# A change to a kernel

A Trainium2 kernel in Tile. Each change is traced through the code before it is run; then its result is given, and at the end why.

## The inputs

From the reference program:

~~~python
kernel_name = 'mk_sandwich_d1_jaxref_r4_343e3b'
_drawn_inputs = setup_inputs
def setup_inputs(seed: int=0):
    np.random.seed(seed)
    _w = jnp.asarray
    def _L0_attn_setup():
        import jax, jax.numpy as jnp
        import numpy as np
        H = 16
        G = 4
        THETA = 10000.0
        def _rope(x, cos, sin):
            x0 = x[..., ::2]
            x1 = x[..., 1::2]
            r0 = x0 * cos - x1 * sin
            r1 = x0 * sin + x1 * cos
            return jnp.stack([r0, r1], axis=-1).reshape(x.shape)
        key = jax.random.key(seed)
        ks = jax.random.split(key, 5)
        B, S, D = (2, 512, 256)
        return {'x': jax.random.normal(ks[0], (B, S, D), jnp.float32), 'Wq': jax.random.normal(ks[1], (D, D), jnp.float32) * 0.02, 'Wk': jax.random.normal(ks[2], (D, D // G), jnp.float32) * 0.02, 'Wv': jax.random.normal(ks[3], (D, D // G), jnp.float32) * 0.02, 'Wo': jax.random.normal(ks[4], (D, D), jnp.float32) * 0.02}
    _L0_attn_in = _L0_attn_setup()
    def _L0_ffn_setup():
        import jax, jax.numpy as jnp
        import numpy as np
        THRESH_FACTOR = 0.7
        def ternary_quantize(w):
            delta = THRESH_FACTOR * jnp.mean(jnp.abs(w))
            return jnp.where(w > delta, 1.0, jnp.where(w < -delta, -1.0, 0.0)).astype(w.dtype)
        key = jax.random.key(seed)
        k1, k2, k3 = jax.random.split(key, 3)
        B, S, D_IN, D_OUT = (8, 1024, 256, 256)
        inp = {'input': jax.random.normal(k1, (B, S, D_IN), dtype=jnp.float32), 'weight': jax.random.normal(k2, (D_OUT, D_IN), dtype=jnp.float32) * (1.0 / np.sqrt(D_IN)), 'alpha': jnp.ones((1,), dtype=jnp.float32), 'bias': jax.random.normal(k3, (D_OUT,), dtype=jnp.float32) * (1.0 / np.sqrt(D_IN))}
        return inp
    _L0_ffn_in = _L0_ffn_setup()
    _d = {'L0_attn_x': _L0_attn_in['x'], 'L0_attn_Wq': _L0_attn_in['Wq'], 'L0_attn_Wk': _L0_attn_in['Wk'], 'L0_attn_Wv': _L0_attn_in['Wv'], 'L0_attn_Wo': _L0_attn_in['Wo'], 'L0_ffn_weight': _L0_ffn_in['weight'], 'L0_ffn_alpha': _L0_ffn_in['alpha'], 'L0_ffn_bias': _L0_ffn_in['bias']}
    _x0 = _d['L0_attn_x']
    _d['L0_attn_x'] = jax.random.normal(jax.random.fold_in(jax.random.key(seed), 1), (8, 1024, 256), dtype=_x0.dtype)
    del _x0
    return _d
def setup_inputs(seed=0):
    import zlib
    import numpy as np
    out = dict(_drawn_inputs(seed))
    spreads = {}
    factors = {'L0_attn_Wq': 3.738, 'L0_attn_Wk': 3.697, 'L0_ffn_bias': 8.0}
    for name, (base, spread) in spreads.items():
        noise = np.random.default_rng([zlib.crc32(name.encode()), seed]).standard_normal(out[name].shape)
        drawn = base * np.exp(spread * noise) if base else spread * noise
        out[name] = jnp.asarray(drawn.astype(out[name].dtype))
    for name, factor in factors.items():
        out[name] = (out[name] * factor).astype(out[name].dtype)
    return out
~~~

## The kernel

This version passes the check below.

~~~python
from contextlib import ExitStack
import concourse.bass as bass
import concourse.tile as tile
from concourse import mybir
from concourse.masks import make_identity
from concourse._compat import with_exitstack
F32 = mybir.dt.float32
F32R = mybir.dt.float32r
AF = mybir.ActivationFunctionType
ALU = mybir.AluOpType
AX = mybir.AxisListType
PSUM = bass.MemoryType.PSUM
DRAM = bass.MemoryType.DRAM
P = 128
H = 16
HKV = 4
G = H // HKV
HD = 16
UT = 4
UQ = UT * P
EPS = 1e-5
THRESH_FACTOR = 0.7
@with_exitstack
def kernel_body(
    ctx: ExitStack,
    tc: tile.TileContext,
    x: bass.AP,
    w_q: bass.AP,
    w_k: bass.AP,
    w_v: bass.AP,
    w_o: bass.AP,
    ffn_w: bass.AP,
    alpha: bass.AP,
    bias: bass.AP,
    cos_q: bass.AP,
    sin_q: bass.AP,
    cos_k: bass.AP,
    sin_k: bass.AP,
    cos_kt: bass.AP,
    sin_kt: bass.AP,
    out: bass.AP,
):
    nc = tc.nc
    B, S, D = x.shape
    DK = HKV * HD
    ROT = D + DK
    QKV = ROT + DK
    ND = D // P
    NK = S // P
    UPB = S // UQ
    NU = B * UPB
    NROW = 3 * HD
    SPU = G * NK
    NSTEP = NU * SPU
    LEAD, START = 11, 10
    const = ctx.enter_context(tc.tile_pool(name="const", bufs=1))
    xp = ctx.enter_context(tc.tile_pool(name="xp", bufs=2))
    small = ctx.enter_context(tc.tile_pool(name="small", bufs=4))
    work = ctx.enter_context(tc.tile_pool(name="work", bufs=2))
    qkp = ctx.enter_context(tc.tile_pool(name="qkp", bufs=1))
    ep = ctx.enter_context(tc.tile_pool(name="ep", bufs=4))
    avp = ctx.enter_context(tc.tile_pool(name="avp", bufs=5))
    tailp = ctx.enter_context(tc.tile_pool(name="tailp", bufs=1))
    dram = ctx.enter_context(tc.tile_pool(name="dram", bufs=3, space=DRAM))
    ps_mx = ctx.enter_context(tc.tile_pool(name="ps_mx", bufs=2, space=PSUM))
    ps_e = ctx.enter_context(tc.tile_pool(name="ps_e", bufs=3, space=PSUM))
    ps_av = ctx.enter_context(tc.tile_pool(name="ps_av", bufs=1, space=PSUM))
    def load_x(u, tag, bufs):
        b, half = divmod(u, UPB)
        t = xp.tile([P, UT, D], F32, tag=tag, name=f"{tag}_{u}", bufs=bufs)
        src = x[b, half * UQ : (half + 1) * UQ, :].rearrange("(t p) d -> p t d", p=P)
        for ts in (slice(0, 2), slice(2, 4)) if u == 0 else (slice(0, 4),):
            nc.sync.dma_start(out=t[:, ts, :], in_=src[:, ts, :])
        return t
    x_sb = {0: load_x(0, "x", 2)}
    ident = const.tile([P, P], F32, name="ident")
    make_identity(nc, ident)
    mhalf = const.tile([P, 2], F32, name="mhalf")
    nc.gpsimd.memset(mhalf, -0.5)
    fill = const.tile([32, 2, P], F32, name="fill")
    for i, value in enumerate((0.0, -1.0)):
        nc.gpsimd.memset(fill[:, i, :], value)
    ident_r = const.tile([P, P], F32R, name="ident_r")
    nc.scalar.copy(ident_r, ident)
    wqkv = tailp.tile([P, ND, QKV], F32, tag="hl0", name="wqkv")
    for src, lo, n in ((w_q, 0, D), (w_k, D, DK), (w_v, ROT, DK)):
        nc.sync.dma_start(
            out=wqkv[:, :, lo : lo + n], in_=src.rearrange("(c p) n -> p c n", p=P)
        )
    cos_q_sb, sin_q_sb = (const.tile([P, S], F32, name=f"{n}_q_sb") for n in ("cos", "sin"))
    cos_k_sb = const.tile([P, NK, DK // 2], F32, name="cos_k_sb")
    sin_k_sb = const.tile([P, NK, DK], F32, name="sin_k_sb")
    nc.sync.dma_start(out=cos_k_sb, in_=cos_k)
    nc.sync.dma_start(out=sin_k_sb, in_=sin_k)
    fill_d = dram.tile([2, 32 * P], F32, tag="fill", name="fill_d", bufs=1)
    for half in range(UPB):
        tok = slice(half * UQ, (half + 1) * UQ)
        nc.sync.dma_start(out=cos_q_sb[:, tok], in_=cos_q[:, tok])
        nc.sync.dma_start(out=sin_q_sb[:, tok], in_=sin_q[:, tok])
        if half == 0:
            nc.sync.dma_start(out=fill_d.rearrange("i (p c) -> p i c", p=32), in_=fill)
            x_sb[1] = load_x(1, "x", 2)
    cos_kt_sb, sin_kt_sb = (const.tile([P, UPB, P], F32, name=f"{n}_kt_sb") for n in ("cos", "sin"))
    nc.sync.dma_start(out=cos_kt_sb, in_=cos_kt)
    nc.sync.dma_start(out=sin_kt_sb, in_=sin_kt)
    bias_bc = const.tile([P, D], F32, name="bias_bc")
    nc.sync.dma_start(out=bias_bc, in_=bias.partition_broadcast(P))
    alpha_bc = const.tile([P, 1], F32, name="alpha_bc")
    nc.sync.dma_start(out=alpha_bc, in_=alpha.partition_broadcast(P))
    k_st, v_aug, q_st = [], [], []
    for i in range(2):
        q_st.append(const.tile([P, G, 2, UQ], F32R, name=f"q_st{i}"))
    for i in range(3):
        k_st.append(const.tile([P, 2, S], F32R, name=f"k_st{i}"))
        v_aug.append(const.tile([P, NK, HKV, 32], F32, name=f"v_aug{i}"))
    def fill_rows(st, value, lo, n):
        width = st.shape[1] * st.shape[2] * (st.shape[3] if len(st.shape) > 3 else 1)
        for a in range(2):
            dst = st[64 * a + lo : 64 * a + lo + n].bitcast(F32)
            nc.sync.dma_start(
                out=dst.rearrange("p j c t -> p (j c t)" if len(st.shape) > 3 else "p c t -> p (c t)"),
                in_=fill_d[value : value + 1, 0:width].to_broadcast([n, width]),
            )
    def fill_constant_parts(i):
        if i > 0:
            fill_rows(k_st[i], 1, NROW, 64 - NROW)
        nc.gpsimd.memset(v_aug[i], 1.0)
    def split_hi(eng, hi, src):
        if eng is nc.gpsimd:
            eng.tensor_scalar(hi, src, 1.0, 0.0, ALU.mult, ALU.add)
        else:
            nc.scalar.copy(hi, src)
    def split_lo(eng, lo, src, hi):
        eng.tensor_tensor(lo, src, hi.bitcast(F32), ALU.subtract)
    def split(eng, hi, lo, src, hi_eng=None):
        split_hi(hi_eng or eng, hi, src)
        split_lo(eng, lo, src, hi)
    def parts_of(w, name):
        return [const.tile(list(w.shape), F32R, name=name + l) for l in "hl"]
    def by_pairs(w):
        return w[:, :, :D].rearrange("p c (m e) -> p c e m", e=2)
    def by_place(w):
        return w[:, :, :D].rearrange("p c (e m) -> p c e m", e=2)
    spare = [1]
    def psum(shape, name, dtype=F32):
        if spare[0]:
            spare[0] += 1
            if spare[0] % 5 < 2:
                return ps_mx.tile(shape, dtype, tag="sm", name=name)
        return ps_e.tile(shape, dtype, tag="se", name=name)
    wt = const.tile([P, ND, D], F32R, name="wt")
    ffn = {}
    def measure():
        ffn["ones"] = work.tile([P, P], F32, tag="qt", name="ones")
        nc.gpsimd.memset(ffn["ones"], 1.0)
        ffn["w"] = tailp.tile([P, ND, D], F32, tag="a0", name="fw")
        nc.sync.dma_start(out=ffn["w"], in_=ffn_w.rearrange("(c p) d -> p c d", p=P))
    def add_up():
        part = ffn["part"] = small.tile([P, 1], F32, tag="part", name="part")
        nc.vector.tensor_reduce(part, ffn["w"], AX.XY, ALU.add, apply_absolute_value=True)
    def threshold():
        tot = psum([P, 1], "tot")
        nc.tensor.matmul(tot, ffn["ones"], ffn["part"], start=True, stop=True)
        delta = ffn["delta"] = small.tile([P, 2], F32, tag="delta", name="delta")
        for i, sign in enumerate((1.0, -1.0)):
            nc.scalar.mul(delta[:, i : i + 1], tot, sign / (D * D))
    def ternarize():
        fw, delta = ffn["w"], ffn["delta"]
        nc.gpsimd.tensor_scalar(delta, delta, THRESH_FACTOR, 0.0, ALU.mult, ALU.add)
        up = ffn["up"] = tailp.tile([P, ND, D], F32, tag="a1", name="up")
        down = tailp.tile([P, ND, D], F32, tag="x10", name="down")
        nc.gpsimd.tensor_scalar(up, fw, delta[:, 0:1], None, ALU.is_gt)
        nc.gpsimd.tensor_scalar(down, fw, delta[:, 1:2], None, ALU.is_lt)
        nc.gpsimd.tensor_tensor(up, up, down, ALU.subtract)
    def transpose_ternary():
        pt = psum([P, ND, D], "pt_w")
        for oc in range(ND):
            for dc in range(ND):
                nc.tensor.transpose(
                    pt[:, dc, oc * P : (oc + 1) * P], ffn["up"][:, oc, dc * P : (dc + 1) * P], ident
                )
        nc.scalar.copy(wt, pt)
    def ln_stats(src):
        n = src.shape[1]
        mv = small.tile([P, 2, 2], F32, tag="mv", name="mv")[:, :n]
        st = small.tile([P, 2, 6], F32, tag="bnst", name="bnst")
        for t in range(n):
            nc.vector.bn_stats(st[:, t, :], src[:, t, :])
        for t in range(n):
            nc.vector.bn_aggr(mv[:, t, :], st[:, t, :])
        sc = small.tile([P, 2, 2], F32, tag="lnsc", name="lnsc")[:, :, :n]
        nc.gpsimd.tensor_scalar(sc[:, 1, :], mv[:, :, 1], EPS, 1.0, ALU.add, ALU.mult)
        nc.gpsimd.tensor_tensor(sc[:, 1, :], sc[:, 1, :], mhalf[:, :n], ALU.pow)
        nc.gpsimd.tensor_scalar(sc[:, 0, :], mv[:, :, 0], -1.0, 0.0, ALU.mult, ALU.add)
        return mv, sc
    def ln_apply(eng, dst, src, stats):
        mv, sc = stats
        for t in range(src.shape[1]):
            if eng is nc.scalar:
                eng.activation(dst[:, t, :], src[:, t, :], AF.Identity, bias=sc[:, 0, t : t + 1])
                eng.mul(dst[:, t, :], dst[:, t, :], sc[:, 1, t : t + 1])
                continue
            eng.tensor_scalar(
                dst[:, t, :],
                src[:, t, :],
                sc[:, 0, t : t + 1] if eng is nc.gpsimd else mv[:, t, 0:1],
                sc[:, 1, t : t + 1],
                ALU.add if eng is nc.gpsimd else ALU.subtract,
                ALU.mult,
            )
    def transposed(src, tag, name, copy=nc.scalar.copy):
        pt = psum([P, ND, 2 * P], f"pt_{name}", F32R)
        for t in range(2):
            for c in range(ND):
                nc.tensor.transpose(
                    pt[:, c, t * P : (t + 1) * P], src[:, t, c * P : (c + 1) * P], ident_r
                )
        dst = work.tile([P, ND, 2 * P], F32R, tag=tag, name=name)
        copy(dst, pt.bitcast(F32))
        return dst
    TERMS = ((0, 0), (0, 1), (1, 0))
    def chunk(part, c):
        return part[c] if isinstance(part, list) else part[:, c]
    def product(out, left, right, terms=TERMS):
        steps = [(i, j, c) for i, j in terms for c in range(ND)]
        for k, (i, j, c) in enumerate(steps):
            nc.tensor.matmul(
                out, chunk(left[i], c), chunk(right[j], c), start=(k == 0), stop=(k == len(steps) - 1)
            )
    def columns(parts, lo, n=P):
        return [part[:, :, lo : lo + n] for part in parts]
    def rotate(eng, x, cos, sin, t2):
        for dst, table in ((t2, sin), (x, cos)):
            eng.tensor_tensor(dst, x, table.unsqueeze(1).to_broadcast(list(x.shape)), ALU.mult)
        eng.tensor_tensor(x[:, 0], x[:, 0], t2[:, 1], ALU.subtract)
        eng.tensor_tensor(x[:, 1], x[:, 1], t2[:, 0], ALU.add)
    dq = {}
    class Project:
        def __init__(self, u, eng):
            self.u, self.eng = u, eng
            self.b, self.half = divmod(u, UPB)
            self.xt, self.sc, self.hl = {}, {}, {}
            self.q_rot = None
            if u not in (1, 2):
                xn = qkp.tile([P, UT, D], F32, tag="xn", name=f"xn_{u}", bufs=2)
                xs = qkp.tile([P, 2, UT, D], F32R, tag="hl", name=f"xs_{u}")
                self.xn = [xn[:, 2 * p : 2 * p + 2, :] for p in range(2)]
                self.xs = [xs[:, :, 2 * p : 2 * p + 2, :] for p in range(2)]
            else:
                self.xn = [
                    tailp.tile([P, 2, D], F32, tag=f"xn{p}", name=f"xn_{u}_{p}") for p in range(2)
                ]
                self.xs = [
                    ep.tile([P, 2, 2, D], F32R, tag="e", name=f"xs_{u}_{p}") for p in range(2)
                ]
        def stats(self, p):
            self.sc[p] = ln_stats(x_sb[self.u][:, 2 * p : 2 * p + 2, :])
        def norm(self, p, eng=None):
            src = x_sb[self.u][:, 2 * p : 2 * p + 2, :]
            ln_apply(eng or self.eng, self.xn[p], src, self.sc[p])
        def hi(self, p, eng=None):
            split_hi(eng or self.eng, self.xs[p][:, 0], self.xn[p])
        def lo(self, p, eng=None):
            split_lo(eng or self.eng, self.xs[p][:, 1], self.xn[p], self.xs[p][:, 0])
        def begin(self, p):
            self.stats(p)
            self.norm(p)
            self.hi(p)
            self.lo(p)
        def x(self, p, l):
            self.xt[p, l] = transposed(self.xs[p][:, l], f"xt{l}", f"xt{l}_{self.u}_{p}")
        def kv(self, p):
            if p == 0:
                self.pkv = psum([P, UQ], f"pkv_{self.u}")
            xt = [self.xt[p, l] for l in range(2)]
            product(self.pkv[:, self.tokens(p)], columns(wqkv_s, D, 2 * DK), xt)
            if p == 1:
                self.kv_t = qkp.tile([P, UQ], F32, tag="kv_t", name=f"kv_t_{self.u}")
                nc.scalar.copy(self.kv_t, self.pkv)
        def v(self):
            lo = 0 if self.u < 2 else DK
            pt = psum([P, UT, P], f"ptv_{self.u}")
            for t in range(UT):
                src = self.kv_t[lo:, t * P : (t + 1) * P]
                nc.tensor.transpose(pt[:, t, lo:], src, ident[lo:, lo:])
            if lo == 0:
                self.k_rot = qkp.tile([P, UT, DK], F32, tag="k_rot", name=f"k_rot_{self.u}")
                nc.scalar.copy(self.k_rot, pt[:, :, :DK])
            if self.u == 0:
                self.split_q(0, (0,))
            nc.scalar.copy(
                v_aug[self.b % 3][:, self.half * UT : (self.half + 1) * UT, :, 0:HD],
                pt[:, :, DK:].rearrange("p t (r d) -> p t r d", d=HD),
            )
        def rotate_k(self, eng=None):
            eng, ts = eng or self.eng, slice(self.half * UT, (self.half + 1) * UT)
            rot = self.k_rot
            t2 = work.tile([P, UT, DK], F32, tag="t2k", name=f"t2k_{self.u}", bufs=1)
            for e in range(2):
                eng.tensor_tensor(
                    t2[:, :, e::2], rot[:, :, 1 - e :: 2], sin_k_sb[:, ts, e::2], ALU.mult
                )
            pairs = rot.rearrange("p t (i e) -> p t i e", e=2)
            cos = cos_k_sb[:, ts].unsqueeze(3).to_broadcast([P, UT, DK // 2, 2])
            eng.tensor_tensor(pairs, pairs, cos, ALU.mult)
            eng.tensor_tensor(rot, rot, t2, ALU.add)
        def split_k(self, eng=None):
            self.k_parts = qkp.tile([P, UT, 2, DK], F32R, tag="k_parts", name=f"ks_{self.u}")
            hi, lo = (self.k_parts[:, :, l] for l in range(2))
            split(eng or self.eng, hi, lo, self.k_rot, nc.scalar)
        def k(self):
            pt = psum([P, UQ], f"ptk_{self.u}", F32R)
            for t in range(UT):
                nc.tensor.transpose(
                    pt[:, t * P : (t + 1) * P],
                    self.k_parts[:, t].rearrange("p l d -> p (l d)"),
                    ident_r,
                )
            self.hl["k"] = qkp.tile([P, UQ], F32R, tag="hlk", name=f"hlk_{self.u}", bufs=2)
            nc.scalar.copy(self.hl["k"], pt.bitcast(F32))
        def kv_and_dram(self):
            u = self.u
            for p in range(2):
                self.kv(p)
            d_k = dram.tile([DK, UQ], F32, tag="d_k", name=f"d_k_{u}")
            nc.sync.dma_start(out=d_k, in_=self.kv_t[:DK])
            self.k_rot = qkp.tile([P, 2, P], F32, tag="k_rot", name=f"k_rot_{u}")
            src = d_k.rearrange("(m e) (g t) -> e g m t", e=2, t=P)
            for e in range(2):
                nc.sync.dma_start(out=self.k_rot[:, e, :], in_=src[e])
        def kt(self):
            rotate(
                self.eng, self.k_rot, cos_kt_sb[:, self.half], sin_kt_sb[:, self.half],
                work.tile([P, 2, P], F32, tag="t2k", name=f"t2k_{self.u}", bufs=1),
            )
            hl = qkp.tile([P, 2, 2, P], F32R, tag="k_parts", name=f"ks_{self.u}")
            split(self.eng, hl[:, 0], hl[:, 1], self.k_rot)
            dk = self.dk = dram.tile([2, DK, UQ], F32, tag="dk", name=f"dk_{self.u}")
            dst = dk.rearrange("l (m e) (g t) -> l e g m t", e=2, t=P)
            for l in range(2):
                for e in range(2):
                    nc.sync.dma_start(out=dst[l, e], in_=hl[:, l, e, :].bitcast(F32))
            self.stack_keys()
        def q_product(self, p):
            if self.q_rot is None:
                self.q_rot = qkp.tile([P, 2, UQ], F32, tag="xn", name=f"q_rot_{self.u}", bufs=2)
            pq = psum([P, 2, 2 * P], f"pq_{self.u}_{p}")
            for e in range(2):
                product(pq[:, e], columns(wqkv_s, e * P), [self.xt[p, l] for l in range(2)])
            nc.scalar.copy(self.q_rot[:, :, self.tokens(p)], pq)
        def tokens(self, p):
            return slice(2 * p * P, 2 * (p + 1) * P)
        def rotate_q(self, p, eng=None):
            eng = eng or self.eng
            ts = slice(self.half * UQ + 2 * p * P, self.half * UQ + 2 * (p + 1) * P)
            rot = self.q_rot[:, :, self.tokens(p)]
            t2 = work.tile([P, 2, 2 * P], F32, tag="t2", name=f"t2_{self.u}_{p}")
            rotate(eng, rot, cos_q_sb[:, ts], sin_q_sb[:, ts], t2)
        def split_q(self, p, parts=(0, 1), eng=None, hi_eng=None):
            if "q" not in self.hl:
                self.hl["q"] = qkp.tile([P, 2, 2, UQ], F32R, tag="hl", name=f"hlq_{self.u}")
            eng, src = eng or self.eng, self.q_rot[:, :, self.tokens(p)]
            hi, lo = (self.hl["q"][:, l, :, self.tokens(p)] for l in range(2))
            if 0 in parts:
                split_hi(hi_eng or eng, hi, src)
            if 1 in parts:
                split_lo(eng, lo, src, hi)
        def q(self, p):
            self.q_product(p)
            self.rotate_q(p)
            self.split_q(p)
        def q_to_dram(self):
            dq[self.u] = dram.tile([2, D, UQ], F32, tag="dq", name=f"dq_{self.u}")
            rows = dq[self.u].rearrange("l (b c i e) t -> l c b i (e t)", c=2, e=2, i=HD // 2)
            for l in range(2):
                for c in range(2):
                    src = self.hl["q"][64 * c : 64 * (c + 1), l].rearrange("p e t -> p (e t)")
                    nc.sync.dma_start(out=rows[l, c], in_=src.bitcast(F32))
        def stack_keys(self):
            keys = slice(self.half * UQ, (self.half + 1) * UQ)
            src = self.dk.rearrange("l (r a d) t -> a l d r t", a=2, d=HD)
            for a in range(2):
                for band, l in enumerate((0, 0, 1)):
                    row = 64 * a + HD * band
                    nc.sync.dma_start(
                        out=k_st[self.b % 3][row : row + HD, :, keys].bitcast(F32), in_=src[a, l]
                    )
    def row_pickers():
        sel = q_st[1].rearrange("p j c t -> p (j c t)")[:, : 4 * G * P]
        nc.vector.memset(sel.bitcast(F32), 0.0)
        sel = sel.rearrange("p (l e j x) -> p l e j x", l=2, e=2, j=G)
        selk = tailp.tile([P, 2, P], F32R, tag="hl1", name="selk")
        nc.vector.memset(selk.bitcast(F32), 0.0)
        half = small.tile([P, P // 2], F32, tag="half", name="half", bufs=1)
        nc.vector.tensor_tensor(half, ident[:, : P // 2], ident[:, P // 2 :], ALU.add)
        eye = half.rearrange("p (a j d) -> p j a d", a=2, j=G)
        for e in range(2):
            for band, l in enumerate((0, 1, 0)):
                rows = sel[:, l, e].rearrange("p j (a b d e) -> p j a b d e", a=2, e=2, d=HD // 2)
                nc.vector.tensor_copy(rows[:, :, :, band, :, e], eye)
        eye = ident.rearrange("p (l r a d) -> p l r a d", l=2, r=2, a=2)
        for band, l in enumerate((0, 0, 1)):
            rows = selk.rearrange("p r (a b d) -> p r a b d", a=2, d=HD)
            nc.vector.tensor_copy(rows[:, :, :, band, :], eye[:, l])
        shift = const.tile([P, 1], F32, name="shift")
        rows = ident.rearrange("p (a d) -> p a d", a=2)[:, :, NROW:]
        nc.vector.tensor_reduce(shift, rows, AX.XY, ALU.add)
        nc.vector.tensor_scalar(shift, shift, -1.0, None, ALU.mult)
        return sel, selk, shift
    class PickRows:
        def __init__(self, sels):
            self.sel, self.selk, self.shift = sels
        def k(self, u, r):
            ps = psum([P, UQ], f"pk_{u}_{r}")
            nc.tensor.matmul(ps, self.selk[:, r], projects[u].hl["k"], start=True, stop=True)
            nc.scalar.activation(
                k_st[0][:, r, u * UQ : (u + 1) * UQ], ps, AF.Identity, bias=self.shift
            )
        def q(self, j, c, p=None):
            tok = slice(0, UQ) if p is None else slice(2 * p * P, 2 * (p + 1) * P)
            ps = psum([P, UQ], f"pqs_{j}_{c}")[:, tok]
            rows = slice(64 * c, 64 * (c + 1))
            for k, (l, e) in enumerate(((0, 0), (0, 1), (1, 0), (1, 1))):
                nc.tensor.matmul(
                    ps,
                    self.sel[rows, l, e, j, :],
                    projects[0].hl["q"][rows, l, e, tok],
                    start=(k == 0),
                    stop=(k == 3),
                )
            copy = nc.vector.tensor_copy if j == p == 0 else nc.scalar.copy
            copy(q_st[0][:, j, c, tok], ps)
    def stack_queries(u):
        for a in range(2):
            for band, l in enumerate((0, 1, 0)):
                row = 64 * a + HD * band
                nc.sync.dma_start(
                    out=q_st[u % 2][row : row + HD].bitcast(F32),
                    in_=dq[u][l].rearrange("(a j c d) t -> a d j c t", c=ND, a=2, j=G)[a],
                )
        fill_rows(q_st[u % 2], 0, NROW, 64 - NROW if u == 1 else 2)
    mx = {}
    def block_queries(i, r2=slice(None)):
        u, j = divmod(i, G)
        if u < NU - 1:
            return q_st[u % 2][:, j, r2, :]
        return q_st[u % 2][:, :, r2, j * P : (j + 1) * P]
    def max_half(k, r2):
        i, m = divmod(k, NK)
        u = i // G
        ch, t = divmod(m, UT)
        queries = block_queries(i, r2)
        queries = queries[:, t * P : (t + 1) * P] if u < NU - 1 else queries[:, t]
        ks = k_st[(u // UPB) % 3]
        if m == 0 and r2 == 0:
            mx[i] = small.tile([P, 2, UT, 2, 2], F32, tag="mx", name=f"mx_{i}")
        sc = ps_mx.tile([P, 2, 512], F32, tag="sm", name=f"sm_{i}_{m}_{r2}")
        for a in range(2):
            rows = slice(64 * a, 64 * a + 64)
            nc.tensor.matmul(
                sc[:, a, :],
                queries[rows],
                ks[rows, r2, ch * 512 : (ch + 1) * 512],
                start=True,
                stop=True,
            )
            yield
        nc.vector.tensor_reduce(mx[i][:, ch, t, :, r2], sc, AX.X, ALU.max)
    mhl = {}
    def shift_split(i):
        m = mx.pop(i)
        mc = small.tile([P, UT, 2, 2], F32, tag="mc", name=f"mc_{i}")
        nc.vector.tensor_tensor(mc, m[:, 0], m[:, 1], ALU.max)
        hl = mhl[i] = small.tile([P, 2, 2, 2 * UT], F32R, tag="mhl", name=f"mhl_{i}")
        order = "(r t)" if i // G < NU - 1 else "(t r)"
        hi, lo = (hl[:, :, l].rearrange(f"p a {order} -> p t a r", r=2) for l in range(2))
        nc.vector.tensor_copy(hi, mc)
        nc.vector.tensor_tensor(lo, mc, hi.bitcast(F32), ALU.subtract)
    def shift_rows(i):
        hl = mhl.pop(i)
        pm = psum([8 * UT, P], f"pm_{i}", F32R)
        nc.tensor.transpose(pm, hl.rearrange("p a l x -> p (a l x)"), ident_r)
        mh = work.tile([8 * UT, P], F32, tag="mh", name=f"mh_{i}")
        nc.scalar.copy(mh, pm.bitcast(F32))
        n = 4 * UT
        for a in range(2):
            row = 64 * a + NROW
            dst = block_queries(i)[row : row + 2].bitcast(F32)
            if len(dst.shape) == 4:
                dst = dst.rearrange("l j c t -> l (j c) t")
            nc.sync.dma_start(out=dst, in_=mh[n * a : n * a + n, :])
    es, av_ps, av_sb, d_av = {}, {}, {}, {}
    def exp_half(n, r2):
        i, kt = divmod(n, NK)
        ks = k_st[(i // G // UPB) % 3]
        queries = block_queries(i, r2)
        e = es[n, r2] = ep.tile([P, 2, 512], F32, tag="e", name=f"e_{i}_{kt}_{r2}")
        late = n + LEAD >= NSTEP
        if late:
            sc2 = ps_mx.tile([P, 2, 512], F32, tag="sm", name=f"se_{i}_{kt}_{r2}")
        for a in range(2):
            rows = slice(64 * a, 64 * a + 64)
            if late:
                sc = sc2[:, a, :]
            else:
                sc = ps_e.tile([P, 512], F32, tag="se", name=f"se_{i}_{kt}_{r2}_{a}")
            nc.tensor.matmul(
                sc if len(queries.shape) == 2 else sc.rearrange("p (j t) -> p j t", j=G),
                ks[rows, r2, kt * P : (kt + 1) * P],
                queries[rows],
                start=True,
                stop=True,
            )
            if not late:
                nc.scalar.activation(e[:, a, :], sc, AF.Exp, scale=1.0 / D**0.5)
            yield
        if late:
            nc.scalar.activation(e, sc2, AF.Exp, scale=1.0 / D**0.5)
    def av_step(n):
        i, kt = divmod(n, NK)
        u, j = divmod(i, G)
        va = v_aug[(u // UPB) % 3]
        if kt == 0:
            av_ps[0] = ps_av.tile([P, UQ], F32, tag="av", name=f"av_{i}")
        e = [es.pop((n, r2)) for r2 in range(2)]
        for r in (1, 2, 3, 0):
            nc.tensor.matmul(
                av_ps[0][32 * r : 32 * r + 32, :],
                va[:, kt, r, :],
                e[r // 2][:, r % 2, :],
                start=(kt == 0),
                stop=(kt == NK - 1),
            )
    def av_out(i):
        u, j = divmod(i, G)
        a = av_sb[u, j] = avp.tile([P, UQ], F32, tag="avsb", name=f"avsb_{i}")
        if i < NU * G - 1:
            nc.scalar.copy(a, av_ps[0])
        else:
            half = UQ // 2
            nc.scalar.copy(a[:, :half], av_ps[0][:, :half])
            nc.vector.tensor_copy(a[:, half:], av_ps[0][:, half:])
        if u < NU - 1:
            if j == 0:
                d_av[u] = dram.tile([H, 32, UQ], F32, tag="d_av", name=f"d_av_{u}")
            nc.sync.dma_start(out=d_av[u][HKV * j : HKV * (j + 1)], in_=a)
    class Tail:
        width = 2
        def __init__(self, u):
            self.u = u
            self.xr = load_x(u, "xr", 1)
            self.a, self.on, self.hl, self.xt, self.x1, self.sc = {}, {}, {}, {}, {}, {}
        def new(self, what, p):
            shape, dtype = ([P, 2, 2, D], F32R) if what == "hl" else ([P, 2, D], F32)
            return tailp.tile(shape, dtype, tag=f"{what}{p}", name=f"{what}_{self.u}_{p}")
        def eng(self, p):
            return nc.gpsimd
        def copy(self, p):
            return nc.scalar.copy
        def tiles(self, p):
            return slice(self.width * p, self.width * (p + 1))
        def fetch(self):
            for c in range(2):
                self.on[c] = self.new("xn", c)
                nc.sync.dma_start(
                    out=self.on[c].rearrange("p t d -> p (t d)"),
                    in_=d_av[self.u][8 * c : 8 * c + 8, 0:HD, :],
                )
            self.den = small.tile([P, UQ // 8], F32, tag="den", name=f"den_{self.u}", bufs=1)
            nc.sync.dma_start(
                out=self.den, in_=d_av[self.u][:, HD, :].rearrange("i (g t) -> i g t", g=8)
            )
        def invert(self):
            nc.vector.reciprocal(self.den, self.den)
            d_rec = dram.tile([2, 2 * HKV, UQ], F32, tag="d_rec", name=f"d_rec_{self.u}")
            nc.sync.dma_start(
                out=d_rec.rearrange("c i (g t) -> (c i g) t", g=8), in_=self.den
            )
            for c in range(2):
                self.a[c] = self.new("a", c)
                nc.sync.dma_start(
                    out=self.a[c].rearrange("p t d -> p (t d)"),
                    in_=d_rec[c].unsqueeze(1).to_broadcast([2 * HKV, HD, UQ]),
                )
        def o(self, c):
            nc.gpsimd.tensor_tensor(self.on[c], self.on[c], self.a[c], ALU.mult)
            self.split(c)
        def heads(self, t):
            tok = slice(t * P, (t + 1) * P)
            return [
                [self.hl[c][:, l].rearrange("p t d -> p (t d)")[:, tok] for c in range(2)]
                for l in range(2)
            ]
        def split(self, p):
            hl = self.hl[p] = self.new("hl", p)
            if self.eng(p) is nc.gpsimd:
                split_hi(nc.gpsimd, hl[:, 0], self.on[p])
            else:
                self.copy(p)(hl[:, 0], self.on[p])
            split_lo(self.eng(p), hl[:, 1], self.on[p], hl[:, 0])
        def x(self, p, l):
            self.xt[p, l] = transposed(self.hl[p][:, l], f"ot{l}", f"ot{l}_{self.u}_{p}")
        def attn(self, p):
            pa = psum([P, self.width, D], f"pa_{self.u}_{p}")
            for t in range(self.width):
                product(pa[:, t, :], self.heads(self.width * p + t), wo_s)
            self.a[p] = self.new("a", p)
            self.copy(p)(self.a[p], pa)
        def add(self, p):
            x1 = self.x1[p] = self.new("x1", p)
            ln_apply(self.eng(p), x1, self.a[p], self.sc[p])
            self.eng(p).tensor_tensor(x1, x1, self.xr[:, self.tiles(p), :], ALU.add)
        def norm(self, p):
            self.on[p] = self.new("xn", p)
            ln_apply(self.eng(p), self.on[p], self.x1[p], self.sc[p])
        def stats_a(self, p):
            self.sc[p] = ln_stats(self.a[p])
            self.add(p)
        def stats_x(self, p):
            self.sc[p] = ln_stats(self.x1[p])
            self.norm(p)
            self.split(p)
        def stats_f(self, p):
            self.sc[p] = ln_stats(self.a[p])
            self.end(p)
        def ffn(self, p):
            eng = self.eng(p)
            pf = psum([P, self.width, D], f"pf_{self.u}_{p}")
            for t in range(self.width):
                xt = columns([self.xt[p, l] for l in range(2)], t * P)
                product(pf[:, t, :], xt, [wt], ((0, 0), (1, 0)))
            f = self.a[p] = self.new("a", p)
            bias = bias_bc.unsqueeze(1).to_broadcast([P, self.width, D])
            if eng is nc.gpsimd:
                nc.scalar.activation(f, pf, AF.Identity, scale=alpha_bc)
                eng.tensor_tensor(f, f, bias, ALU.add)
            else:
                eng.scalar_tensor_tensor(f, pf, alpha_bc, bias, ALU.mult, ALU.add)
        def end(self, p):
            u, f = self.u, self.a[p]
            ln_apply(self.eng(p), f, f, self.sc[p])
            self.eng(p).tensor_tensor(f, self.x1[p], f, ALU.add)
            b, half = divmod(u, UPB)
            tiles = out[b, half * UQ : (half + 1) * UQ, :].rearrange("(t p) d -> p t d", p=P)
            nc.sync.dma_start(out=tiles[:, self.tiles(p), :], in_=f)
    class LastTail(Tail):
        width = 1
        def __init__(self, u):
            super().__init__(u)
            self.xn = qkp.tile([P, UT, D], F32, tag="xn", name="xn_last", bufs=2)
        def new(self, what, p):
            i = (B - 3) % 3 if what == "x1" else (B - 2) % 3
            if what == "xn":
                return self.xn[:, p : p + 1]
            if what == "hl":
                tile = k_st[i][:, p // 2, (p % 2) * 2 * D : (p % 2 + 1) * 2 * D]
                return tile.rearrange("p (l t d) -> p l t d", l=2, t=1)
            return v_aug[i][:, 2 * p : 2 * p + 2].rearrange("p t r d -> p (t r d)").unsqueeze(1)
        def eng(self, p):
            return nc.vector if p else nc.gpsimd
        def copy(self, p):
            return nc.vector.tensor_copy if p == 1 else nc.scalar.copy
        def heads(self, t):
            return [self.xt[t, l] for l in range(2)]
        def n(self, t):
            pt = psum([P, G, HKV, 32], f"po_{self.u}_{t}")
            for j in range(G):
                nc.tensor.transpose(
                    pt[:, j].rearrange("p r d -> p (r d)"),
                    av_sb[self.u, t][:, j * P : (j + 1) * P],
                    ident,
                )
            if self.eng(t) is nc.gpsimd:
                po = work.tile([P, G, HKV, 32], F32, tag="qt", name=f"pos_{self.u}_{t}")
                nc.scalar.copy(po, pt)
                pt = po
            rec = small.tile([P, G, HKV], F32, tag="rec", name=f"rec_{self.u}_{t}")
            nc.vector.reciprocal(rec, pt[:, :, :, HD])
            self.on[t] = self.new("xn", t)
            nc.vector.tensor_tensor(
                self.on[t][:, 0, :].rearrange("p (j r d) -> p j r d", r=HKV, d=HD),
                pt[:, :, :, 0:HD],
                rec.unsqueeze(3).to_broadcast([P, G, HKV, HD]),
                ALU.mult,
            )
            self.split(t)
        def o(self, p):
            xt = transposed(self.hl[p][:, :, 0, :], "ot0", f"ot_{self.u}_{p}", self.copy(p))
            for l in range(2):
                self.xt[p, l] = xt[:, :, l * P : (l + 1) * P]
        x = o
        def sa(self, p):
            self.sc[p] = ln_stats(self.a[p])
        sf = sa
        def sx(self, p):
            self.sc[p] = ln_stats(self.x1[p])
        def warm(self, n):
            for _ in range(n):
                nc.tensor.matmul(self.junk, ident_r, k_st[1][:, 0, :UQ], start=True, stop=True)
    todo = {}
    def at(step, f, *args):
        assert step >= -START
        todo.setdefault(step, []).append((f, args))
    projects, tails = {}, {}
    def begin_project(u):
        projects[u] = Project(u, nc.gpsimd)
    def begin_tail(u):
        tails[u] = Tail(u) if u < NU - 1 else LastTail(u)
    def part(of, u, name, *args):
        getattr(of[u], name)(*args)
    wo_s = []
    def prepare_wo():
        wo = tailp.tile([P, ND, D], F32, tag="hl1", name="wo")
        rows = w_o.rearrange("(r c h d) n -> h r d c n", r=HKV, c=2, h=2)
        for i in range(2 * HKV):
            nc.sync.dma_start(out=wo[HD * i : HD * (i + 1)], in_=rows[i // HKV, i % HKV])
        wo_s.extend(parts_of(wo, "wo"))
        split(nc.gpsimd, *wo_s, wo)
    def load(u):
        x_sb[u] = load_x(u, "x", 2)
    P_PARTS = (
        (26, "begin", 0), (33, "x", 0, 0), (34, "x", 0, 1), (42, "begin", 1), (44, "x", 1, 0),
        (47, "x", 1, 1), (49, "kv_and_dram"), (51, "q", 0), (52, "kt"), (53, "v"), (55, "q", 1),
        (57, "q_to_dram"),
    )
    L_PARTS = (
        (12, "n", 0), (13, "o", 0), (15, "attn", 0), (16, "stats_a", 0), (19, "stats_x", 0),
        (21, "n", 1), (22, "x", 0), (23, "o", 1), (23, "ffn", 0), (24, "attn", 1),
        (25, "stats_a", 1), (25, "stats_f", 0), (26, "n", 2), (27, "stats_x", 1), (28, "o", 2),
        (29, "attn", 2), (29, "x", 1), (30, "stats_a", 2), (30, "ffn", 1), (31, "stats_f", 1),
    )
    FIRST = (45, 49, 50, 51, 55, 56, 57, 61, 60, 59, 63, 64)
    T_PARTS = (
        (1, "fetch"), (6, "invert"), (7, "o", 0), (8, "o", 1), (10, "attn", 0), (13, "attn", 1),
        (13, "stats_a", 0), (17, "stats_a", 1), (19, "stats_x", 0), (23, "stats_x", 1),
        (24, "x", 0, 0), (25, "x", 0, 1), (26, "ffn", 0), (27, "x", 1, 0), (29, "x", 1, 1),
        (31, "ffn", 1), (31, "stats_f", 0), (33, "stats_f", 1),
    )
    warm = []
    def keep_warm(n):
        for _ in range(n):
            nc.tensor.matmul(warm[0], ident_r, sels[0][:, 0, 0], start=True, stop=True)
    x_parts = [("x", p, l) for p in range(2) for l in range(2)]
    pick = lambda name, *args: getattr(picks[0], name)(*args)
    def first(name, *args):
        return lambda: getattr(projects[0], name)(*args)
    def second(name, *args):
        return lambda: getattr(projects[1], name)(*args)
    def third(name, *args):
        return lambda: getattr(projects[2], name)(*args)
    for k, fs in enumerate((
        [second("x", 1, 0), second("x", 1, 1), second("kv", 0)],
        [second("kv", 1), (pick, "q", 0, 0, 1), (pick, "q", 0, 1, 1), second("v"),
         second("rotate_k", nc.vector), second("split_k", nc.vector)],
        [second("k"), (pick, "q", 1, 0), (pick, "k", 1, 0), (pick, "k", 1, 1)],
        [(pick, "q", 1, 1), second("q_product", 0)],
        [second("q_product", 1), third("stats", 0), third("norm", 0, nc.scalar), (keep_warm, 2)],
        [third("stats", 1), third("hi", 0, nc.scalar), third("lo", 0), (pick, "q", 2, 0),
         (keep_warm, 3)],
        [(pick, "q", 2, 1), third("norm", 1, nc.scalar), third("hi", 1, nc.scalar),
         third("lo", 1), (keep_warm, 3), (fill_constant_parts, 1)],
        [third("x", 0, 0), third("x", 0, 1), (pick, "q", 3, 0), (keep_warm, 2)],
        [third("x", 1, 0), third("x", 1, 1), second("rotate_q", 0), (keep_warm, 2)],
        [third("kv_and_dram"), second("split_q", 0)],
        [third("v"), second("rotate_q", 1), (pick, "q", 3, 1)],
        [second("split_q", 1), second("q_to_dram")],
        [third("kt")],
        [],
        [(fill_constant_parts, 2)],
        [],
        [third("q", 0)],
        [],
        [third("q", 1), (stack_queries, 1)],
        [third("q_to_dram")],
    )):
        for f in fs:
            at(k - START, *(f if isinstance(f, tuple) else (f,)))
    for u in range(3, NU):
        start = SPU * (u - 4)
        steps = FIRST if u == 3 else [k for k, *_ in P_PARTS]
        at(start + steps[0] - 6, load, u)
        if u == 3:
            for k, stage in (
                (7, measure), (9, prepare_wo), (11, add_up), (13, threshold), (15, ternarize),
                (22, transpose_ternary),
            ):
                at(k, stage)
        at(start + steps[0] - 1, begin_project, u)
        for k, (_, *p) in zip(steps, P_PARTS):
            at(start + k, part, projects, u, *p)
    for u in range(2, NU):
        at(SPU * (u - 1) + 1, stack_queries, u)
    for u in range(NU - 1):
        start = SPU * (u + 1)
        at(start + 1, begin_tail, u)
        for k, *p in T_PARTS:
            at(start + (k - 3 if u == NU - 2 and k > 1 else k), part, tails, u, *p)
    at(SPU * (NU - 1) + 8, begin_tail, NU - 1)
    for k, *p in L_PARTS:
        at(SPU * (NU - 1) + k, part, tails, NU - 1, *p)
    def halves_by(n):
        return 2 * (n + 1 + START) + (0 if n < 2 else 1 if n < 5 else 2 * (LEAD - START))
    def banked(n):
        names = ("x", "q", "v", "kv_and_dram", "attn", "ffn", "n", "o")
        return any(f is part and args[2] in names[: 6 + 2 * (n > SPU * (NU - 1))] for f, args in todo.get(n, ()))
    def step(n):
        first, end = halves_by(n - 1), halves_by(n)
        ahead = [divmod(h, 2) for h in range(first, min(end, 2 * NSTEP))]
        for r2 in range(max(2, len(ahead))):
            halves = []
            if 0 <= n < NSTEP and r2 < 2:
                halves.append(exp_half(n, r2))
            if r2 < len(ahead):
                halves.append(max_half(*ahead[r2]))
            for a in range(2):
                for half in halves:
                    next(half)
                if r2 == 0 and n > NK and n % NK == 1 and a == (1 if banked(n) else 0):
                    av_out(n // NK - 1)
            for half in halves:
                next(half, None)
            if r2 == (1 if ahead else 0):
                if due and due[0][0] <= end // 2 - 1:
                    shift_rows(due.pop(0)[1])
                for f, args in todo.pop(n, ()):
                    f(*args)
        if n > 0:
            av_step(n - 1)
        for k, r2 in ahead:
            i, m = divmod(k, NK)
            if r2 == 1 and m == NK - 1:
                shift_split(i)
                due.append((k + (1 if i < 2 else 2), i))
    E = mybir.EngineType
    due, picks = [], []
    with tc.manual_schedule(engines={E.PE, E.DVE, E.Activation, E.Pool}):
        sels = row_pickers()
        warm.append(ps_av.tile([P, UQ], F32, tag="av", name="warm"))
        keep_warm(11)
        p0 = projects[0] = Project(0, nc.vector)
        p1 = projects[1] = Project(1, nc.gpsimd)
        for p in range(2):
            p0.stats(p)
        wqkv_s = parts_of(wqkv, "wqkv")
        nc.scalar.copy(by_place(wqkv_s[0]), by_pairs(wqkv))
        nc.scalar.copy(wqkv_s[0][:, :, D:], wqkv[:, :, D:])
        for p in range(2):
            p0.norm(p)
            p0.hi(p)
        for p in range(2):
            p0.lo(p)
        split_lo(nc.gpsimd, wqkv_s[1][:, :, D:], wqkv[:, :, D:], wqkv_s[0][:, :, D:])
        split_lo(nc.gpsimd, by_place(wqkv_s[1]), by_pairs(wqkv), by_place(wqkv_s[0]))
        fill_constant_parts(0)
        for p in range(2):
            p1.stats(p)
        load(2)
        p2 = projects[2] = Project(2, nc.gpsimd)
        for p in x_parts:
            part(projects, 0, *p)
        p0.q_product(0)
        p0.kv(0)
        p0.kv(1)
        p0.rotate_q(0)
        p0.v()
        p1.norm(0)
        p1.hi(0)
        p1.lo(0)
        p1.norm(1)
        p0.q_product(1)
        p0.rotate_k()
        p0.split_k()
        p0.split_q(0, (1,))
        p1.hi(1, nc.scalar)
        p0.rotate_q(1, nc.gpsimd)
        p0.k()
        spare[0] = 0
        picks.append(PickRows(sels))
        picks[0].q(0, 0, 0)
        p1.lo(1, nc.vector)
        picks[0].k(0, 0)
        picks[0].q(0, 1, 0)
        picks[0].k(0, 1)
        p1.x(0, 0)
        p1.x(0, 1)
        p0.split_q(1, eng=nc.gpsimd, hi_eng=nc.scalar)
        for n in range(-START, 2):
            step(n)
    with tc.manual_schedule(engines={E.PE, E.DVE, E.Activation}):
        for n in range(2, NSTEP + 1):
            step(n)
        av_out(NU * G - 1)
        assert not todo and not due
    spare[0] = 1
    with tc.manual_schedule(engines={E.PE, E.DVE, E.Activation, E.Pool}):
        last = tails[NU - 1]
        last.junk = ps_av.tile([P, UQ], F32, tag="av", name="junk")
        for name, p in (
            ("stats_x", 2), ("n", 3), ("warm", 5), ("o", 3), ("warm", 4), ("attn", 3), ("x", 2),
            ("warm", 4), ("sa", 3), ("ffn", 2), ("warm", 8), ("add", 3), ("sx", 3), ("sf", 2),
            ("norm", 3), ("split", 3), ("warm", 8), ("x", 3), ("end", 2), ("warm", 4), ("ffn", 3),
            ("stats_f", 3),
        ):
            getattr(last, name)(p)
def _tables(S, D, DK):
    import numpy as np
    inv = np.float32(1.0) / np.float32(10000.0) ** (
        np.arange(0, D, 2, dtype=np.float32) / np.float32(D)
    )
    ang = np.arange(S, dtype=np.float32)[:, None] * inv[None, :]
    c, s = np.cos(ang), np.sin(ang)
    ck, sk = (np.concatenate([t[:, : HD // 2]] * (DK // HD), axis=1) for t in (c, s))
    of_kt = [
        t.reshape(-1, UT, P, DK // 2).transpose(1, 3, 0, 2).reshape(P, -1, P) for t in (ck, sk)
    ]
    sk = np.stack([-sk, sk], axis=-1).reshape(S, DK)
    of_k = [t.reshape(S // P, P, -1).transpose(1, 0, 2) for t in (ck, sk)]
    return [np.ascontiguousarray(t).astype(np.float32) for t in (c.T, s.T, *of_k, *of_kt)]
_TABLES = ["cos_q", "sin_q", "cos_k", "sin_k", "cos_kt", "sin_kt"]
_INS = [
    "L0_attn_x",
    "L0_attn_Wq",
    "L0_attn_Wk",
    "L0_attn_Wv",
    "L0_attn_Wo",
    "L0_ffn_weight",
    "L0_ffn_alpha",
    "L0_ffn_bias",
]
def kernel(**inputs):
    import numpy as np
    import concourse.bacc as bacc
    from concourse.bass_utils import run_bass_kernel_spmd
    nc = bacc.Bacc("TRN2", target_bir_lowering=False, num_devices=1)
    given = {name: np.ascontiguousarray(inputs[name]) for name in _INS}
    shape = given["L0_attn_x"].shape
    tables = _tables(shape[1], shape[2], given["L0_attn_Wk"].shape[1])
    for name, table in zip(_TABLES, tables):
        given[f"rope_{name}"] = table
    arrays, args = {}, []
    for name, a in given.items():
        arrays[f"in_{name}"] = a
        args.append(
            nc.dram_tensor(
                f"in_{name}", a.shape, mybir.dt.from_np(a.dtype), kind="ExternalInput"
            ).ap()
        )
    args.append(nc.dram_tensor("out_x", shape, F32, kind="ExternalOutput").ap())
    with tile.TileContext(nc, schedule_with_timeline_sim=True) as tc:
        kernel_body(tc, *args)
    r = run_bass_kernel_spmd(nc, [arrays], core_ids=[0])
    return r.results[0]["out_x"]
~~~

## The check

Each version is built for the chip and then run in the instruction-level simulator with its race detector on. The run must end, and the outputs must be finite and agree with the reference within bounds. A version can fail by a data race, a semaphore race, a deadlock, NaN or inf, wrong values, a read of memory that it has not written, or a refusal by the build. The simulator fills memory that was never written with NaN and refuses most reads of bytes that still belong to an earlier tile. Tile gives a tile its slot at its first write; tiles of one tag take their slots in the order in which the code first writes them, while other ready work may be reordered; a deadlock over slots is found when the kernel is built. The race detector takes semaphore waits and drains, with what follows from them, as order. Queue order serves between TensorE's matmuls and transposes, except in the row-tile case below; on another engine it does not order a compute instruction's write after an earlier compute instruction's read, whatever the distance. It also counts as data races, when nothing orders them, two engines on one PSUM bank and 32-partition quadrant, reads included; two matmuls from different row tiles of one tiling mode into one bank and quadrant; and two Pool instructions in which different Q7 cores both read or both write the same 16 partitions, the cores being counted from each operand's start partition. A wait on an engine's compute instruction covers its earlier compute instructions. Most reads of SBUF or PSUM bytes last written under another tensor's name are refused, padding included.

## Change 1, to the kernel above

~~~diff
--- before.py
+++ after.py
@@ -719,8 +719,8 @@
     def load(u):
         x_sb[u] = load_x(u, "x", 2)
     P_PARTS = (
-        (26, "begin", 0), (33, "x", 0, 0), (34, "x", 0, 1), (42, "begin", 1), (44, "x", 1, 0),
-        (47, "x", 1, 1), (49, "kv_and_dram"), (51, "q", 0), (52, "kt"), (53, "v"), (55, "q", 1),
+        (17, "begin", 0), (24, "x", 0, 0), (25, "x", 0, 1), (41, "begin", 1), (45, "x", 1, 0),
+        (48, "x", 1, 1), (49, "kv_and_dram"), (51, "v"), (52, "kt"), (53, "q", 0), (55, "q", 1),
         (57, "q_to_dram"),
     )
     L_PARTS = (
@@ -729,12 +729,12 @@
         (25, "stats_a", 1), (25, "stats_f", 0), (26, "n", 2), (27, "stats_x", 1), (28, "o", 2),
         (29, "attn", 2), (29, "x", 1), (30, "stats_a", 2), (30, "ffn", 1), (31, "stats_f", 1),
     )
-    FIRST = (45, 49, 50, 51, 55, 56, 57, 61, 60, 59, 63, 64)
+    FIRST = (45, 49, 50, 51, 55, 56, 57, 59, 60, 61, 63, 64)
     T_PARTS = (
-        (1, "fetch"), (6, "invert"), (7, "o", 0), (8, "o", 1), (10, "attn", 0), (13, "attn", 1),
-        (13, "stats_a", 0), (17, "stats_a", 1), (19, "stats_x", 0), (23, "stats_x", 1),
-        (24, "x", 0, 0), (25, "x", 0, 1), (26, "ffn", 0), (27, "x", 1, 0), (29, "x", 1, 1),
-        (31, "ffn", 1), (31, "stats_f", 0), (33, "stats_f", 1),
+        (1, "fetch"), (7, "invert"), (8, "o", 0), (9, "o", 1), (15, "attn", 0), (18, "attn", 1),
+        (18, "stats_a", 0), (21, "stats_a", 1), (23, "stats_x", 0), (27, "x", 0, 0),
+        (28, "x", 0, 1), (29, "ffn", 0), (29, "stats_x", 1), (32, "x", 1, 0), (33, "x", 1, 1),
+        (34, "ffn", 1), (34, "stats_f", 0), (37, "stats_f", 1),
     )
     warm = []
     def keep_warm(n):
@@ -794,7 +794,9 @@
         start = SPU * (u + 1)
         at(start + 1, begin_tail, u)
         for k, *p in T_PARTS:
-            at(start + (k - 3 if u == NU - 2 and k > 1 else k), part, tails, u, *p)
+            if u == NU - 2 and k > 1:
+                k -= 3 if k < 10 else 6
+            at(start + k, part, tails, u, *p)
     at(SPU * (NU - 1) + 8, begin_tail, NU - 1)
     for k, *p in L_PARTS:
         at(SPU * (NU - 1) + k, part, tails, NU - 1, *p)
~~~

### Trace

1. The diff by hunk.
 - `P_PARTS`: `begin 0` moves from 26 to 17, and `x 0 0` / `x 0 1` move from 33/34 to 24/25. `begin 1` goes 42→41, and `x 1 *` goes 44/47→45/48. The `q 0` and `v` entries swap, giving `v` 51, `kt` 52, `q 0` 53. Touched: `xn` (2 slots), `hl` (1), work tags `xt0`/`xt1` (2 each), PSUM `se` (3), `k_rot`, `v_aug`.
 - `FIRST`: 61,60,59 become 59,60,61.
 - `T_PARTS`: the tail stages run later, up to 37. Touched: tailp tags `a*`, `hl*`, `xn*`, `x1*` and work tags `ot0`/`ot1`.
 - Tail loop: for `u == NU - 2` and k > 1, k shrinks by 3 below 10 and by 6 above.

2. Constants. S=1024 gives `NK`=8, `SPU`=4·8=32, `UPB`=2, `NU`=16, `NSTEP`=512. Parts of project u are placed at `start = SPU * (u - 4)`, so start is -32 for u=3, 0 for u=4 and 32 for u=5.

3. `FIRST` with the new `P_PARTS`. The zip pairs them in order, so for u=3 the steps are: begin0 13, x00 17, x01 18, begin1 19, x10 23, x11 24, kv 25, v 27, kt 28, q0 29, q1 31, q_to_dram 32. The old pairing gave v 59, kt 60, q0 61 too, so project 3 is unmoved. The reordering in `FIRST` only compensates for the swap.

4. Project 4 (start 0). New: load 11, begin_project 16, begin0 17, x00 24, x01 25, begin1 41, x10 45, x11 48. Old: begin0 26, x00 33, x01 34. Project 4's first transposes now overlap project 3, whose `xt` reads last until step 31.

5. Does `hl` (one slot) deadlock? `xs_3` is first written at 13 and last read by the x11 transposes at 24. `xs_4` is first written by `split_hi` on Pool, traced at 17, before begin1 of project 3 at 19. From step 2 on, `manual_schedule(engines={E.PE, E.DVE, E.Activation})` leaves Pool out, so the ready begin1 work of project 3 may go ahead of the blocked `split_hi`. In step 24, u=3's x11 was registered first, so PE transposes `xs_3`, the slot frees, and Pool writes `xs_4` for x00 of project 4. PE stalls there, but no cycle forms through `hl`. `hlq_3` (29) then waits for `xs_4` until x11 at 48. Its data reach `stack_queries(3)`, through `q_to_dram`, at 32·2+1=65, which leaves room.

6. `xn` (two slots). `xn_3` is released after begin1 at 19, `xn_4` takes the second slot, and `q_rot_3` at 29 takes the first. This closes.

7. `xt0`, from `dst = work.tile([P, ND, 2 * P], F32R, tag=tag, name=name)` with `work` at `bufs=2`. First writes in code order: `xt0_3_0` (step 17), `xt0_3_1` (23), `xt0_4_0` (24). The third needs the slot of `xt0_3_0`. Who reads that tile last? `kv` at 25 reads it through `xt = [self.xt[p, l] for l in range(2)]`. `q_product(0)` at 29 reads it through `product(pq[:, e], columns(wqkv_s, e * P), [self.xt[p, l] for l in range(2)])`. The release therefore comes after PE matmuls of step 29. In the old schedule `xt0_4_0` was written at 33, after q0 (29) and q1 (31), so both slots were free.

8. Can the writer wait without blocking? The write is `copy(dst, pt.bitcast(F32))` with `nc.scalar.copy`. Activation is in the manual set, so its instructions keep code order and this copy sits ahead of every later Activation instruction. PE is also manual and must pass steps 25 to 28 before the q0 matmuls. Each of those steps has two `exp_half` calls with two `ps_e` tiles each, i.e. four `se` tiles per step. Each is freed only by `nc.scalar.activation(e[:, a, :], sc, AF.Exp, ...)`, which is behind the blocked copy.

9. Count the slots. `se` has three. `pt_xt0_4_0` holds one until the blocked copy reads it, so at most two remain. In step 25 the first two exp matmuls can fill those two, and the third waits for an Exp that cannot issue. `late` is `n + 11 >= 512`, false here, and `spare[0] = 0` keeps `psum()` on `ps_e` as well. PE stops in step 25 and never reaches step 29. The cycle is: copy of `xt0_4_0` → release of `xt0_3_0` → PE q0 at 29 → PE step 25 matmul → `se` slot → Activation Exp → copy of `xt0_4_0`.

10. Could another slot free up? `xt0_3_1` is read by `kv` at 25 and q1 at 31, which is later still. Projects 0 to 2 finished with their `xt0` tiles earlier (project 2's q1 runs at step 18-10=8). Nothing else uses tag `xt0`; the tails use `ot0`.

11. Steady state, for comparison. Project 5 has x00 at 56 and x01 at 57. Project 4 has q0 at 53 and q1 at 55. The slots are free by then, so the new `P_PARTS` is sound between u and u+1 for u≥4. Only the 3/4 boundary collides, because `FIRST` keeps project 3 late. `xs_5` at 49 against `hlq_4` at 53 repeats the Pool pattern of step 5.

12. `v` before `kt` for u≥4: `kv_t` is written in `kv_and_dram` at 49 and read at 51, and for u≥2 `v` touches `kv_t[64:]` and `v_aug`, but not `k_rot`. `v_aug[b % 3]` was last used by batch b-3, long finished. This is harmless.

13. Tails. The last part is at 37, while the next tail's fetch is at 33 and writes only `xn0`/`xn1` and `den`. The old `xn1` is last read by `split` traced at 29. The next `a*` writes come at 32+7=39, after `end(1)` at 37, and the next `hl*` at 40, after x11 at 33. For u=14, k=37 becomes 31 and k=7 becomes 4, ahead of 8→5, so order holds.

14. Weighing. The tail changes and the `v` swap close. The `xt0` reuse at step 24 needs an event that PE can reach only after Activation moves on, and both engines are in fixed order, so the cycle exists on every schedule. The forecast is a slot deadlock, found while the kernel is built.

Verdict before the run: it deadlocks (chance of passing: 4 in 100).

### Result

The version deadlocked.

~~~text
DeadlockException: Deadlock detected!
Tile xr_1_3211 (needed by I-3212, InstDMACopy from kernel.py::73) is waiting for a slot of tag 'xr' of pool 'xp' (bufs=1); all of that tag's slots are held by xr_0_1998.
Tile x_6_3566 (needed by I-3567, InstDMACopy from kernel.py::73) is waiting for a slot of tag 'x' of pool 'xp' (bufs=2); all of that tag's slots are held by x_4_1170, x_5_2314.
Tile xt0_4_0_1634 (needed by I-1635, InstTensorCopy from kernel.py::219) is waiting for a slot of tag 'xt0' of pool 'work' (bufs=2); all of that tag's slots are held by xt0_3_0_1377, xt0_3_1_1594.
Tile se_3_1_1_0_1655 (needed by I-1656, InstMatmult from kernel.py::507) is waiting for a slot of tag 'se' of pool 'ps_e' (bufs=3); all of that tag's slots are held by pt_xt0_4_0_1629, se_3_1_0_0_1641, se_3_1_0_1_1646.
If the tiles on a line above must be live at the same time, raise bufs= for their tag or give some of them another tag.
  line 951, in kernel: with tile.TileContext(nc, schedule_with_timeline_sim=True) as tc:
~~~

## Trying a fix

Steps 7 to 9 found it: the message's `xt0_4_0` is the copy placed at 24, `xt0_3_0` and `xt0_3_1` await reads at 29 and 31, and `se_3_1_0_1` starves on three slots. Only project 4 needs its two transposes after those reads; `begin` may stay early.

~~~diff
--- before.py
+++ after.py
@@ -779,4 +779,6 @@
         start = SPU * (u - 4)
         steps = FIRST if u == 3 else [k for k, *_ in P_PARTS]
+        if u == 4:
+            steps[1:3] = 33, 34
         at(start + steps[0] - 6, load, u)
         if u == 3:
~~~

At 33 and 34 project 3's `q` parts at 29 and 31 are already traced, so both `xt` tags have free slots. Project 5 starts its transposes at 56, after project 4's last read at 55. The remaining risk is the one-slot `hl`: `xs_5` now precedes `hlq_4`, which waits for step 80, before `stack_queries` at 97. The later tail stages, untested so far, keep their tag order. No buffer is added, so a pass is likely. Chance of passing: 83 in 100.

The patched version passed the check.

The run confirms the cure for the check; the patched version was not run on a chip. Project 4 gives up nine steps of earlier transposing and keeps its early `begin`. "after those reads" asks too much: both tiles take slots freed after the read at 29, so by the slot rule step 29, where project 3's part is traced first, and steps 30 to 32 were open too, though none of them was run. The sentence on `se_3_1_0_1` names the wrong tile: by the message `se_3_1_1_0` starves, and `se_3_1_0_1` holds one of the three slots. A third `work` buffer for `xt0` and `xt1` is another place; its space is untested.

## Why change 1 failed

The deciding rule comes from the code and the message: a slot is free only after its tile's last reader, and two engines kept in code order by `manual_schedule` cannot pass a blocked instruction. Before the change, project 4's first transposes stood at 33 and 34, behind both of project 3's `q` parts.

On a chip. The build stops while the instructions are being ordered, so no program exists and nothing reaches a chip.

The trace in hindsight. The forecast was right, and by the real cause; steps 7 to 9 decided it.

Step 13 is false at one boundary: "The next `a*` writes come at 32+7=39, after `end(1)` at 37". For tail 14 `invert` is at 480+4=484, before tail 13's `stats_f 1` at 448+37=485. That write is a DMA and so outside the fixed engine order, and the patched version has the same steps and passes.

The patched version also keeps the swap of `q 0` and `v`, `FIRST` and the tail timing, so the check accepts them together. It runs projects from 5 on with `begin 0` at 17 and `x 0 0` at 24, which bears out step 11's claim for them.

To carry over. When a stage that writes a rotating tag is moved earlier in a fixed engine order, list the last reader of each tile holding a slot, at every boundary between stages, including one where a special schedule such as `FIRST` meets the regular one. Then check whether that reader's engine needs, directly or through other slots, anything queued behind the blocked write.
